# A change to a kernel

A Trainium2 kernel in raw Bass. Each change is traced through the code before it is run; then its result is given, and at the end why.

## The inputs

The reference program's inputs, by name, type and shape:

~~~text
x: float32 [32, 112, 256]
ctx_768: float32 [32, 375, 192]
L0_xattn_Wq: float32 [256, 1024]
L0_xattn_Wkv: float32 [192, 2048]
L0_xattn_Wproj: float32 [1024, 256]
L0_xattn_bproj: float32 [256]
L0_ffn_gate_w: float32 [256, 8]
L0_ffn_gate_up_w: float32 [8, 256, 1024]
L0_ffn_down_w: float32 [8, 512, 256]
~~~

## The kernel

This version passes the check below. Parts that the changes do not touch are left out, as marked.

~~~python
from contextlib import ExitStack
import numpy as np
import concourse.bass as bass
from concourse import mybir
from concourse.alu_op_type import AluOpType as ALU
F32 = mybir.dt.float32
F32R = mybir.dt.float32r
BF16 = mybir.dt.bfloat16
I32 = mybir.dt.int32
U32 = mybir.dt.uint32
ACT = mybir.ActivationFunctionType
AX = mybir.AxisListType
B, LQ, C = 32, 112, 256
LKV, CTX = 375, 192
H, DK = 16, 64
HD = H * DK
P = 128
NP = B // 2
KT, KR = 3, LKV // 3
LKE = LKV + 1
NJ = HD // P
HB = H // 2
# ... lines 23 to 28 stand in the diff
assert CAP == TOK
STRIDE = CAP + P
NT = (2 * TOK + E * (P - 1)) // P
# ... lines 32 to 37 stand in the diff
        out += [("xT", 0), ("xT", 1)]
    if step % 2 == 1:
        out.append(("K", step // 2))
        if odd:
            out.append(("q", step // 2))
    if step in (2, 4, 6):
        out.append(("V", (1, step // 2 - 1)))
    if step in (10, 12, 14):
# ... lines 46 to 56 left out
class Ahead:
    def __init__(self, i):
        self.items = START if i is None else LAST if isinstance(i, int) and i == NP - 1 else PAIR
        k = 0 if i is None else i
        base = 0 if i is None else 1
        self.first = i is None
# ... lines 63 to 84 left out
def known(v):
    return isinstance(v, int)
def there(v, end):
    return not known(v) or 0 <= v < end
def over_pairs(eng, body, first=1, end=NP - 1, tail=True):
# ... lines 90 to 97 left out
def over_tiles(body_of, eng):
    body_of(0)
    with eng.Fori(1, NT // 4) as i:
        body_of(i)
    body_of(NT // 4)
def row_at(t, b):
    return t[:, b, :] if known(b) else t[:, bass.ds(b, 1), :].rearrange("p o k -> p (o k)")
def dram_at(t, b):
# ... lines 106 to 113 stand in the diff
        stack.enter_context(nc.sbuf_tensor("arena", [P, size // 4], F32))
        place = {"at": base + 64}
        def sb(name, shape, dt):
            bytes_ = int(np.prod(shape[1:])) * (2 if dt == BF16 else 4)
            t = nc.alloc_sbuf_tensor_at(name, shape, dt, offset=place["at"])
            place["at"] += (bytes_ + 31) // 32 * 32
            assert place["at"] <= base + size, name
            return t
        def sem(name):
            return stack.enter_context(nc.semaphore(name))
        ident = sb("ident", [P, P], F32)
        before = sb("before", [LQ, LQ], BF16)
        ones = sb("ones", [LQ, P], BF16)
        iota_e = sb("iota_e", [P, E], F32)
        le_mask = sb("le_mask", [P, E, E], F32)
# ... lines 129 to 144 stand in the diff
        WqH = sb("WqH", [P, 2, HD], F32R)
        WqL = sb("WqL", [P, 2, HD], F32R)
        WkvH = sb("WkvH", [P, 2 * HD], F32R)
# ... lines 148 to 157 stand in the diff
        yB = sb("yB", [P, 2, LKE], F32R)
        K_h = sb("K_h", [P, NJ, LKE], F32R)
        K_l = sb("K_l", [P, NJ, LKE], F32R)
        q_h = sb("q_h", [P, NJ, 2 * LQ], F32R)
        q_l = sb("q_l", [P, NJ, 2 * LQ], F32R)
# ... lines 163 to 175 stand in the diff
        stat1 = sb("stat1", [LQ, 2, 6], F32)
        mv1 = sb("mv1", [LQ, 2, 2], F32)
        std1 = sb("std1", [LQ, 2, 2], F32)
# ... lines 179 to 185 stand in the diff
        minus_half = sb("minus_half", [LQ, 2], F32)
        hnT = sb("hnT", [P, 2, LQ], F32)
        neg_top = sb("neg_top", [LQ, 1], F32)
        gates = sb("gates", [LQ, E], F32)
        top = sb("top", [LQ, E], F32)
        top_i = sb("top_i", [LQ, E], U32)
        top_f = sb("top_f", [LQ, 2], F32)
# ... lines 193 to 196 left out
        rank2 = sb("rank2", [LQ, 2], F32)
        bin_row = sb("bin_row", [LQ, 2, 2], I32)
        top_sum = sb("top_sum", [LQ, 1], F32)
        inv_top = sb("inv_top", [LQ, 1], F32)
        part1_end = place["at"]
        wd_at = base + size - E * FJ * C * 4
# ... lines 203 to 223 stand in the diff
        cum = sb("cum", [P, E], F32)
        cum_ex = sb("cum_ex", [P, E], F32)
        t_te = sb("t_te", [P, NT, E], F32)
        t_tc = sb("t_tc", [P, NT, E], F32)
# ... lines 228 to 236 stand in the diff
        down_ps = banks[6:8]
        raw_in = [sem(f"raw_in{k}") for k in range(2)]
        small_in = sem("small_in")
        consts = sem("consts")
        passed = sem("passed")
# ... lines 242 to 251 left out
        pv_made = sem("pv_made")
# ... lines 253 to 257 left out
        st2, ag2, eps2, rs2, hn_done = sem("st2"), sem("ag2"), sem("eps2"), sem("rs2"), sem("hn_done")
# ... lines 259 to 261 left out
        onehot_done, chosen_done = sem("onehot_done"), sem("chosen_done")
# ... lines 263 to 287 stand in the diff
            def load_y(b, slot):
                rows = ctx_in[b:b + 1] if known(b) else ctx_in[bass.ds(b, 1)]
                rows = rows.rearrange("o (k p) c -> p (o k) c", p=KR)
                sp.dma_start(y_sb[:, slot, :, 0:CTX], rows).then_inc(y_in[slot], 16)
                sp.dma_start(y_sb[:, slot, :, CTX:2 * P], rows[:, :, P:CTX]).then_inc(y_in[slot], 16)
            def load_x(pair):
                rows = x[bass.ds(2 * pair, 2)] if not known(pair) else x[2 * pair:2 * pair + 2]
                sp.dma_start(x_sb[:], rows.rearrange("b q c -> q b c")).then_inc(x_in, 16)
            sp.sem_inc(x2_out[1], 16)
# ... lines 297 to 302 left out
            sp.dma_start(gw[:], gate_w.rearrange("(k p) e -> p k e", p=P)).then_inc(small_in, 16)
            sp.dma_start(bias[:], bproj.rearrange("(o c) -> o c", o=1).to_broadcast([LQ, C])).then_inc(small_in, 16)
# ... lines 305 to 311 left out
            sp.wait_ge(xn_done, 2)
# ... lines 313 to 322 stand in the diff
                    sp.wait_ge(w_lo, 4)
                    sp.dma_start(Wgu[:, 0, 1].bitcast(F32),
                                 gate_up_w[0].rearrange("(k p) n -> p k n", p=P)).then_inc(wgu_raw[0], 16)
                    sp.dma_start(Wd[:, early:E].rearrange("p e k n -> p (e k) n"),
                                 down_w[early:E].rearrange("e (k p) n -> p (e k) n", p=P)).then_inc(wd_early, 16)
                for odd in (0, 1):
                    b = 2 * i + odd
                    if there(b, B):
                        if not known(b) or b >= 2:
                            sp.wait_ge(xb_done, b - 1)
                        sp.dma_start(x_res[:, odd, :], dram_at(x, b)).then_inc(xres_in[odd], 16)
# ... lines 334 to 343 left out
            sp.wait_ge(plan, N_PLAN)
            sp.wait_ge(counts_made, B)
            sp.wait_ge(gates_done, B)
            sp.wait_ge(x2_out[0], 16 * NP)
            sp.wait_ge(x2_out[1], 16 * NP + 16)
            sp.wait_ge(scattered[0], 32 * NP)
            sp.wait_ge(scattered[1], 32 * NP)
            sp.wait_ge(pads_out, 16 * E)
            sp.wait_ge(idle_out, 16 * IDLE)
            def load_rows(t, slot):
# ... lines 354 to 392 stand in the diff
            pool.memset(le_mask[:], 1.0).then_inc(consts, 1)
            pool.memset(minus_half[:], -0.5).then_inc(consts, 1)
            pool.memset(running[:], 0.0).then_inc(consts, 1)
            pool.memset(tile_expert[:], 0).then_inc(consts, 1)
            for t in (yA_h, yA_l, yB):
                pool.memset(t[:, :, LKV:LKE].bitcast(F32), 0.0).then_inc(consts, 1)
            pool.iota(iota_e[:], [[1, E]], base=0, channel_multiplier=0,
                      allow_small_or_imprecise_dtypes=True).then_inc(consts, 1)
            pool.iota(iota_tile[:], [[P, CAP // P]], base=0, channel_multiplier=0,
                      allow_small_or_imprecise_dtypes=True).then_inc(consts, 1)
            pool.iota(iota_t[:], [[1, NT]], base=0, channel_multiplier=0,
                      allow_small_or_imprecise_dtypes=True).then_inc(consts, 1)
            pool.iota(iota_p[:], [[STRIDE, E]], base=0, channel_multiplier=1,
                      allow_small_or_imprecise_dtypes=True).then_inc(consts, 1)
# ... lines 407 to 412 stand in the diff
                               pattern=[[1, E], [-1, E]], channel_multiplier=0).then_inc(consts, 1)
            def norm_x(pair):
                pool.wait_ge(ag1, 2 * pair + 2)
                pool.sem_inc(passed, 1)
                pool.tensor_scalar(std1[:, :, 0], mv1[:, :, 1], EPS, None, ALU.add).then_inc(eps1, 1)
# ... lines 418 to 423 left out
                pool.sem_inc(passed, 1)
                for r in range(2):
                    pool.tensor_scalar(xn[:, r, :], x_sb[:, r, :], mv1[:, r, 0:1], std1[:, r, 1:2],
                                       ALU.subtract, ALU.mult).then_inc(xn_done, 1)
# ... lines 428 to 443 stand in the diff
                    if there(b, B):
# ... lines 445 to 448 left out
                            pool.wait_ge(x2_done, b - 1)
# ... lines 450 to 455 stand in the diff
                        pool.tensor_scalar(std2[:, 0:1], mv2[:, 1:2], EPS, None, ALU.add).then_inc(eps2, 1)
                        pool.wait_ge(eps2, b)
                        pool.tensor_tensor(std2[:, 1:2], std2[:, 0:1], minus_half[:, 0:1], ALU.pow).then_inc(rs2, 1)
                        if not known(b) or b >= 3:
# ... lines 460 to 495 stand in the diff
                act.wait_ge(raw_in[slot], 16 * loads)
                nc.scalar.mul(dst, raw[:, slot, :], scale).then_inc(w_hi, 1)
            def evacuate(a, k):
                odd, step, kind, arg = a.items[k]
                src = A_ps[a.bank(k)]
                act.wait_ge(made, a.made(k))
                if kind == "V":
                    half, t = arg
                    nc.scalar.copy(V[:, t, half * 512:half * 512 + 512], src[0:KR, :]).then_inc(v_done, 1)
# ... lines 505 to 526 left out
            def pair(i):
                a = Ahead(i) if there(i, NP) else None
                for odd in (0, 1):
                    b = 2 * i + odd
                    for s in range(H):
# ... lines 532 to 536 left out
                        if there(g, B * H):
# ... lines 538 to 540 left out
                            nc.scalar.activation(prob[:, s % 2, :], S_ps[s % 2][0:LQ, 0:LKV], ACT.Exp,
                                                 bias=neg_max[:, s % 2:s % 2 + 1],
# ... lines 543 to 545 left out
                        if s % 2 == 1 and there(g - 1, B * H):
                            act.wait_ge(probT_made, g)
# ... lines 548 to 553 stand in the diff
                            act.wait_ge(OT_made, n + 1)
                            nc.scalar.copy(OT_h[:, 4 * half:4 * half + 4, :].rearrange("p j q -> p (j q)"),
                                           C_ps[:, 0:4 * LQ]).then_inc(OT_hi, 1)
                        for k in items[1:]:
                            evacuate(a, k)
                        if s == 13 and there(b - 1, B):
# ... lines 560 to 565 stand in the diff
            act.wait_ge(x2_out[0], 16 * NP)
# ... lines 567 to 578 stand in the diff
            hi_of_rows(0, 0)
            def four_tiles(i):
                for k in range(4):
                    t = 4 * i + k
                    if there(t, NT):
                        act.wait_ge(gate_made, t + 1)
                        if not known(t) or t >= 1:
                            act.wait_ge(hid_done, t)
                        nc.scalar.activation(silu[:], gate_ps[k % 2][:], ACT.Silu).then_inc(silu_done, 1)
                    if there(t + 1, NT):
                        hi_of_rows(t + 1, (k + 1) % 2)
                    if there(t - 1, NT):
# ... lines 591 to 597 stand in the diff
            def norm_x(pair):
# ... lines 599 to 601 left out
                for r in range(2):
                    nc.vector.bn_stats(stat1[:, r, :], x_sb[:, r, :]).then_inc(st1, 1)
                for r in range(2):
                    dve.wait_ge(st1, 2 * pair + 1 + r)
                    dve.sem_inc(passed, 1)
                    nc.vector.bn_aggr(mv1[:, r, :], stat1[:, r, :]).then_inc(ag1, 1)
            def low_part(a, k):
                odd, step, kind, arg = a.items[k]
# ... lines 610 to 649 left out
            def normalise(n, k):
                dve.wait_ge(inv_done, n + 1)
                dve.wait_ge(pv_made, HB * n + HB)
                nc.vector.tensor_tensor(O_sb[:, k * 512:k * 512 + 512].rearrange("p (h d) -> p h d", h=HB),
                                        O_ps[0:LQ, :].rearrange("p (h d) -> p h d", h=HB),
                                        inv_sum[:].unsqueeze(2).to_broadcast([LQ, HB, DK]),
                                        ALU.mult).then_inc(O_done, 1)
            def residual(i, b, slot):
# ... lines 658 to 661 left out
                nc.vector.tensor_tensor(x2[:, slot, :], C_ps[0:LQ, 0:C], x_bias[:, slot, :], ALU.add).then_inc(x2_done, 1)
# ... lines 663 to 670 stand in the diff
                nc.vector.max(top[:], gates[:]).then_inc(top_done, 1)
# ... lines 672 to 678 stand in the diff
                dve.wait_ge(topf_done, b + 1)
                nc.vector.tensor_tensor(onehot[:], iota_e[0:LQ, :].unsqueeze(1).to_broadcast([LQ, 2, E]),
                                        top_f[:].unsqueeze(2).to_broadcast([LQ, 2, E]),
                                        ALU.is_equal).then_inc(onehot_done, 1)
                dve.wait_ge(tsum_done, b + 1)
                nc.vector.reciprocal(inv_top[:], top_sum[:]).then_inc(tinv_done, 1)
# ... lines 685 to 691 stand in the diff
                dve.wait_ge(binat_done, b + 1)
                nc.vector.tensor_tensor(running[:], C_ps[:, E:2 * E], running[:], ALU.add).then_inc(running_done, 1)
                nc.vector.tensor_tensor(picked[:], onehot[:], bin_at[:].unsqueeze(1).to_broadcast([LQ, 2, E]),
                                        ALU.mult).then_inc(picked_done, 1)
                dve.wait_ge(picked_done, b + 1)
                nc.vector.tensor_reduce(rank2[:], picked[:], AX.X, ALU.add).then_inc(rank_done, 1)
# ... lines 698 to 705 stand in the diff
                    b = 2 * i + odd
                    for s in range(H):
                        g = H * b + s
# ... lines 709 to 712 left out
                        if there(g, B * H):
                            dve.wait_ge(scores_made, g + 1)
# ... lines 715 to 721 stand in the diff
                            invert_sums(2 * b, 0)
                        if s == 1 and there(b - 2, B):
                            assign(b - 2, odd)
                        items = a.at(odd, s) if a else []
                        for k in items[:1]:
                            low_part(a, k)
                        if s % 2 == 0 and there(g - 1, B * H):
                            dve.wait_ge(probT_made, g)
                            if not known(g) or g >= 3:
                                dve.wait_ge(pv_made, g - 2)
                            nc.vector.tensor_copy(probT[:, 1, :], PT_ps[1][0:KR, 0:KT * LQ]).then_inc(probT_odd, 1)
                        if s in (3, 11) and there(b - (s == 3), B):
                            half = int(s == 3)
                            dve.wait_ge(OT_hi, 2 * (b - half) + half + 1)
                            nc.vector.tensor_tensor(OT_l[:, 4 * half:4 * half + 4, :].rearrange("p j q -> p (j q)"),
# ... lines 737 to 744 stand in the diff
                        if s == 12 and not odd and (not known(i) or i + 1 < NP):
                            norm_x(i + 1)
                        if there(b - 1, B):
                            if s == 13:
                                dve.wait_ge(logits_made, b)
                                nc.vector.tensor_reduce(neg_top[:], C_ps[0:LQ, 0:E], AX.X, ALU.max,
# ... lines 751 to 757 left out
            def step(ins):
                done[0] += 1
# ... lines 760 to 766 stand in the diff
            step(nc.vector.tensor_reduce(n_tiles[:], t_cmp[:], AX.X, ALU.add))
            step(nc.vector.tensor_tensor(t_ee[:], n_tiles[:].unsqueeze(1).to_broadcast([P, E, E]), le_mask[:], ALU.mult))
            step(nc.vector.tensor_reduce(cum[:], t_ee[:], AX.X, ALU.add))
            step(nc.vector.tensor_tensor(cum_ex[:], cum[:], n_tiles[:], ALU.subtract))
            step(nc.vector.tensor_tensor(t_te[:], cum[:].unsqueeze(1).to_broadcast([P, NT, E]),
                                         iota_t[:].unsqueeze(2).to_broadcast([P, NT, E]), ALU.is_le))
            step(nc.vector.tensor_reduce(e_of[:], t_te[:], AX.X, ALU.add))
            step(nc.vector.tensor_tensor(t_tc[:], t_te[:], cum[:].unsqueeze(1).to_broadcast([P, NT, E]), ALU.mult))
            step(nc.vector.tensor_reduce(prev[:], t_tc[:], AX.X, ALU.max))
            step(nc.vector.tensor_tensor(within[:], iota_t[:], prev[:], ALU.subtract))
# ... lines 777 to 796 stand in the diff
                    if there(t - 1, NT):
                        dve.wait_ge(hidT_made, t)
# ... lines 799 to 825 stand in the diff
            def split_product(dst, pairs):
                todo = [(w, m) for wh, wl, mh, ml in pairs for w, m in ((wh, mh), (wh, ml), (wl, mh))]
                for n, (w, m) in enumerate(todo):
                    last = mm(dst, w, m, start=n == 0, stop=n == len(todo) - 1)
                return last
            def make(a, k, pair):
                odd, step, kind, arg = a.items[k]
# ... lines 833 to 842 left out
                if kind == "yT":
                    slot = 0 if step < 0 else odd
                    pe.wait_ge(y_in[slot], 32 * (1 if a.first else pair + 2))
                    for t in range(KT):
                        last = nc.tensor.transpose(dst[:, t * KR:t * KR + KR], y_sb[:, slot, t, arg * P:arg * P + P],
# ... lines 848 to 915 left out
            def weigh(a, i, odd, s, g):
# ... lines 917 to 927 left out
                for t in range(KT):
                    last = mm(O_ps[0:LQ, head % HB * DK:head % HB * DK + DK], probT[:, k, t * LQ:t * LQ + LQ],
                              V[:, t, head * DK:head * DK + DK], start=t == 0, stop=t == KT - 1)
                last.then_inc(pv_made, 1)
            def turn_O(half):
                for j in range(4):
                    last = nc.tensor.transpose(C_ps[:, j * LQ:j * LQ + LQ],
                                               O_sb[:, (4 * half + j) * P:(4 * half + j) * P + P], ident[0:LQ, 0:LQ])
                last.then_inc(OT_made, 1)
            def after_attention(b, s, odd):
# ... lines 938 to 947 left out
                if s == 5 and there(b - 1, B):
# ... lines 949 to 951 left out
                    split_product(C_ps[0:LQ, 0:C], [(OT_h[:, j, :], OT_l[:, j, :], WpH[:, j, :], WpL[:, j, :])
                                                    for j in range(NJ)]).then_inc(proj_made, 1)
                if s == 8 and there(b - 1, B):
# ... lines 955 to 961 stand in the diff
                    pe.wait_ge(O_done, 2 * b + 1)
# ... lines 963 to 965 left out
                if s == 13 and there(b - 1, B):
# ... lines 967 to 971 left out
                    for t in range(2):
                        last = mm(C_ps[0:LQ, 0:E], hnT[:, t, :], gw[:, t, :], start=t == 0, stop=t == 1)
# ... lines 974 to 995 left out
            def turn_rows(i, t, slot):
                pe.wait_ge(h_in_ld[slot], 16 * (i + 1))
                for j in range(2):
                    last = nc.tensor.transpose(hT_ps[:, j * P:j * P + P], h_in[:, slot, j * P:j * P + P], ident[:])
# ... lines 1000 to 1010 left out
            def four_tiles(i):
                experts = experts_from(i, -1, 4) + experts_from(i, 3, 1)
                for k in range(4):
                    t = 4 * i + k
# ... lines 1015 to 1021 stand in the diff
                    if there(t - 1, NT):
                        pe.wait_ge(hid_done, t)
                        if not known(t) or t >= 2:
                            pe.wait_ge(hidT_done, t - 1)
                        for j in range(FJ):
                            last = nc.tensor.transpose(hidT_ps[:, j * P:j * P + P], hid[:, j * P:j * P + P], ident[:])
                        last.then_inc(hidT_made, 1)
                    if there(t + 1, NT):
                        turn_rows(i if k < 3 else i + 1, t + 1, (k + 1) % 4)
                    if there(t, NT):
                        if not known(t) or t >= 2:
                            pe.wait_ge(hid_done, t - 1)
                        hidden(up_ps[k % 2][:], e, k % 2, 1).then_inc(up_made, 1)
                    if there(t - 1, NT):
                        pe.wait_ge(hidT_done, t)
                        if known(t) and t == 1:
                            pe.wait_ge(wd_early, 16)
                            pe.wait_ge(wd_in, 16)
                        if not known(t) or t >= 3:
                            pe.wait_ge(y_done, t - 2)
                        for j in range(FJ):
                            last = mm(down_ps[(k + 1) % 2][:, 0:C], hidT[:, j, :], Wd[:, experts[k], j, :],
                                      start=j == 0, stop=j == FJ - 1)
                        last.then_inc(down_made, 1)
# ... lines 1046 to 1061 left out
~~~

## The check

Each version is built for the chip and then run in the instruction-level simulator with its race detector on. The run must end, and the outputs must be finite and agree with the reference within bounds. A version can fail by a data race, a semaphore race, a deadlock, NaN or inf, wrong values, a read of memory that it has not written, or a refusal by the build. The simulator fills memory that was never written with NaN and refuses most reads of bytes that still belong to an earlier tile. The race detector takes semaphore waits and drains, with what follows from them, as order. Queue order serves between TensorE's matmuls and transposes, except in the row-tile case below; on another engine it does not order a compute instruction's write after an earlier compute instruction's read, whatever the distance. It also counts as data races, when nothing orders them, two engines on one PSUM bank and 32-partition quadrant, reads included; two matmuls from different row tiles of one tiling mode into one bank and quadrant; and two Pool instructions in which different Q7 cores both read or both write the same 16 partitions, the cores being counted from each operand's start partition. A wait on an engine's compute instruction covers its earlier compute instructions. Most reads of SBUF or PSUM bytes last written under another tensor's name are refused, padding included.

## Change 1, to the kernel above

~~~diff
--- before.py
+++ after.py
@@ -23,6 +23,7 @@
 CT = CTX - P
 EPS = 1e-5
 SCALE = DK ** -0.5
+G = 4
 E, FF = 8, 512
 TOK = B * LQ
 CAP = TOK // P * P
@@ -32,6 +33,7 @@
 assert NT % 4 == 3
 IDLE = NT - 2 * TOK // P
 FJ = FF // P
+W = C + 2
 def ahead(odd, step):
     out = []
     if step == 0 and odd:
@@ -106,8 +108,8 @@
     return t[b] if known(b) else t[bass.ds(b, 1)].rearrange("o q c -> (o q) c")
 def attention_and_experts(nc, x, ctx_in, Wq, Wkv, Wproj, bproj, gate_w, gate_up_w, down_w, out):
     x2_dram = nc.dram_tensor("x2_scratch", [B, LQ, C], F32).ap()
-    bins = nc.dram_tensor("bins", [E * STRIDE + IDLE * P, C], F32).ap()
-    y_dram = nc.dram_tensor("expert_rows", [NT * P, C], F32).ap()
+    bins = nc.dram_tensor("bins", [E * STRIDE + IDLE * P, W], F32).ap()
+    y_dram = nc.dram_tensor("expert_rows", [2 * TOK + (E + IDLE) * P, C], F32).ap()
     with ExitStack() as stack:
         base = (nc.sbuf_base + 63) // 64 * 64
         size = (nc.sbuf_usable_end - base) // 64 * 64 - 64
@@ -129,16 +131,13 @@
         iota_tile = sb("iota_tile", [P, CAP // P], F32)
         iota_t = sb("iota_t", [P, NT], F32)
         iota_p = sb("iota_p", [P, E], F32)
-        zero = sb("zero", [P, C], F32)
         running = sb("running", [P, E], F32)
-        choice = sb("choice", [LQ, B, 2], F32)
-        rank = sb("rank", [LQ, B, 2], F32)
-        share = sb("share", [LQ, B, 2], F32)
-        row_of = sb("row_of", [LQ, B, 2], I32)
         tile_row = sb("tile_row", [P, NT], I32)
         tile_expert = sb("tile_expert", [P, NT + 5], I32)
-        row_now = sb("row_now", [LQ, 4, 2], I32)
         pad_row = sb("pad_row", [P, E], I32)
+        dest = sb("dest", [LQ, 2], F32)
+        dest_now = sb("dest_now", [P, 4], I32)
+        share_now = sb("share_now", [P, 4], F32)
         wgu_at = place["at"]
         raw = sb("raw", [P, 2, 2 * 2 * FF], F32)
         shared_from = place["at"]
@@ -148,10 +147,6 @@
         WkvL = sb("WkvL", [P, 2 * HD], F32R)
         WkvT = sb("WkvT", [P, 2 * HD], F32R)
         WkvU = sb("WkvU", [CT, 2 * HD], F32R)
-        WpH = sb("WpH", [P, NJ, C], F32R)
-        WpL = sb("WpL", [P, NJ, C], F32R)
-        gw = sb("gw", [P, 2, E], F32)
-        bias = sb("bias", [LQ, C], F32)
         y_sb = sb("y_sb", [KR, 2, KT, 2 * P], F32)
         yA_h = sb("yA_h", [P, 2, LKE], F32R)
         yA_l = sb("yA_l", [P, 2, LKE], F32R)
@@ -163,13 +158,18 @@
         V = sb("V", [KR, KT, HD], F32)
         prob = sb("prob", [LQ, 2, LKV], F32)
         probT = sb("probT", [KR, 2, KT * LQ], F32)
+        x_sb = sb("x_sb", [LQ, 2, C], F32)
+        assert place["at"] >= shared_from + (E - 1) * 2 * 2 * 2 * FF * 4
+        WpH = sb("WpH", [P, NJ, C], F32R)
+        WpL = sb("WpL", [P, NJ, C], F32R)
+        gw = sb("gw", [P, 2, E], F32)
+        bias = sb("bias", [LQ, C], F32)
         neg_max = sb("neg_max", [LQ, 2], F32)
         row_sum = sb("row_sum", [LQ, 2, HB], F32)
         inv_sum = sb("inv_sum", [LQ, HB], F32)
         O_sb = sb("O_sb", [LQ, HD], F32)
         OT_h = sb("OT_h", [P, NJ, LQ], F32R)
         OT_l = sb("OT_l", [P, NJ, LQ], F32R)
-        x_sb = sb("x_sb", [LQ, 2, C], F32)
         xn = sb("xn", [LQ, 2, C], F32)
         xT_h = sb("xT_h", [P, 2, 2 * LQ], F32R)
         xT_l = sb("xT_l", [P, 2, 2 * LQ], F32R)
@@ -179,7 +179,8 @@
         x_res = sb("x_res", [LQ, 2, C], F32)
         x_bias = sb("x_bias", [LQ, 2, C], F32)
         x2 = sb("x2", [LQ, 2, C], F32)
-        hn = sb("hn", [LQ, 2, C], F32)
+        hn = sb("hn", [LQ, 2, 2, W], F32)
+        pad_rows = sb("pad_rows", [P, E, W], F32)
         stat2 = sb("stat2", [LQ, 6], F32)
         mv2 = sb("mv2", [LQ, 2], F32)
         std2 = sb("std2", [LQ, 2], F32)
@@ -203,21 +204,18 @@
         early = -(-(part1_end - wd_at) // (FJ * C * 4))
         place["at"] = wgu_at
         Wgu = sb("Wgu", [P, E, 2, 2, 2 * FF], F32R)
-        h_in = sb("h_in", [P, 4, C], F32)
+        scratch_at = place["at"]
+        h_in = sb("h_in", [P, 4, W], F32)
         hT_h = sb("hT_h", [P, 2, 2, P], F32R)
         hT_l = sb("hT_l", [P, 2, 2, P], F32R)
         silu = sb("silu", [P, FF], F32)
         hid = sb("hid", [P, FF], F32)
         hidT = sb("hidT", [P, FJ, P], F32)
         y_out = sb("y_out", [P, 2, C], F32)
-        g_rows = sb("g_rows", [LQ, 4, 2, C], F32)
-        g_x = sb("g_x", [LQ, 4, C], F32)
-        g_sum = sb("g_sum", [LQ, 4, C], F32)
-        g_out = sb("g_out", [LQ, 4, C], F32)
         assert place["at"] <= wd_at
         place["at"] = wd_at
         Wd = sb("Wd", [P, E, FJ, C], F32)
-        place["at"] = shared_from
+        place["at"] = scratch_at
         t_cmp = sb("t_cmp", [P, E, CAP // P], F32)
         n_tiles = sb("n_tiles", [P, E], F32)
         t_ee = sb("t_ee", [P, E, E], F32)
@@ -228,9 +226,11 @@
         e_of = sb("e_of", [P, NT], F32)
         prev = sb("prev", [P, NT], F32)
         within = sb("within", [P, NT], F32)
-        t_be = sb("t_be", [LQ, 2 * B, E], F32)
-        t_bc = sb("t_bc", [LQ, 2 * B, E], F32)
-        first_tile = sb("first_tile", [LQ, 2 * B], F32)
+        place["at"] = shared_from
+        g_rows = sb("g_rows", [LQ, 2, 2, G, C], F32)
+        g_x = sb("g_x", [LQ, 2, G, C], F32)
+        g_sum = sb("g_sum", [LQ, 2, G, C], F32)
+        g_out = sb("g_out", [LQ, 2, G, C], F32)
         banks = [stack.enter_context(nc.psum_tensor(f"bank{k}", [P, 512], F32)) for k in range(8)]
         S_ps, PT_ps, A_ps, O_ps, C_ps = banks[0:2], banks[2:4], banks[4:6], banks[6], banks[7]
         gate_ps, up_ps, hT_ps, hidT_ps = banks[0:2], banks[2:4], banks[4], banks[5]
@@ -263,25 +263,27 @@
         counts_made, binat_done, running_done = sem("counts_made"), sem("binat_done"), sem("running_done")
         picked_done, rank_done, row_done = sem("picked_done"), sem("rank_done"), sem("row_done")
         tsum_done, tinv_done = sem("tsum_done"), sem("tinv_done")
-        kept = sem("kept")
+        hn_twin = sem("hn_twin")
+        kept, next_dest = sem("kept"), sem("next_dest")
         scattered = [sem("scattered0"), sem("scattered1")]
+        pads_ready = sem("pads_ready")
         idle_out, pads_out = sem("idle_out"), sem("pads_out")
         plan = sem("plan")
         wd_early, wd_in = sem("wd_early"), sem("wd_in")
         wgu_raw = [sem(f"wgu_raw{e}") for e in range(E)]
-        wgu_hi, wgu_lo = sem("wgu_hi"), sem("wgu_lo")
+        wgu_hi, wgu_hi0 = sem("wgu_hi"), sem("wgu_hi0")
+        wgu_lo = [sem("wgu_lo_pool"), sem("wgu_lo_dve")]
+        dest_done = sem("dest_done")
         h_in_ld = [sem(f"h_in{k}") for k in range(4)]
         hT_made, hT_hi, hT_lo = sem("hT_made"), sem("hT_hi"), sem("hT_lo")
         gate_made, up_made, silu_done, hid_done = sem("gate_made"), sem("up_made"), sem("silu_done"), sem("hid_done")
         hidT_made, hidT_done, down_made, y_done = sem("hidT_made"), sem("hidT_done"), sem("down_made"), sem("y_done")
         y_store = [sem("y_store0"), sem("y_store1")]
-        g_in = [sem(f"g_in{k}") for k in range(4)]
-        gx_in = [sem(f"gx_in{k}") for k in range(4)]
-        row_ready = sem("row_ready")
+        g_in = [sem(f"g_in{k}") for k in range(2)]
         gsum_done, gout_done = sem("gsum_done"), sem("gout_done")
-        out_store = [sem(f"out_store{k}") for k in range(4)]
-        N_CONSTS = 18
-        N_PLAN = 18
+        out_store = [sem(f"out_store{k}") for k in range(2)]
+        N_CONSTS = 19
+        N_PLAN = 14
         block = stack.enter_context(nc.Block())
         @block.sync
         def _(sp):
@@ -313,10 +315,10 @@
             load_x(1)
             sp.wait_ge(made, a.made([k for k, it in enumerate(START) if it[2:] == ("yT", 1)][1]))
             load_y(3, 1)
-            sp.wait_ge(consts, 1)
+            sp.wait_ge(pads_ready, 1)
             for k in range(IDLE):
                 r = E * STRIDE + k * P
-                sp.dma_start(bins[r:r + P, :], zero[:]).then_inc(idle_out, 16)
+                sp.dma_start(bins[r:r + P, :], pad_rows[:, k, :]).then_inc(idle_out, 16)
             def pair(i):
                 a = Ahead(i)
                 if known(i) and i == NP - 2:
@@ -354,39 +356,39 @@
                 r = sp.value_load(tile_row[0:1, t:t + 1] if known(t) else tile_row[0:1, bass.ds(t, 1)],
                                   min_val=0, max_val=E * STRIDE + (IDLE - 1) * P)
                 sp.dma_start(h_in[:, slot, :], bins[bass.ds(r, P), :]).then_inc(h_in_ld[slot], 16)
-            def load_x2(b, slot):
-                sp.dma_start(g_x[:, slot, :], dram_at(x2_dram, b)).then_inc(gx_in[slot], 16)
             for t in range(3):
                 load_rows(t, t)
-            for b in range(4):
-                load_x2(b, b)
             def four_tiles(i):
                 for k in range(4):
                     t = 4 * i + k
                     if there(t + 3, NT):
                         if not known(t) or t >= 1:
                             sp.wait_ge(hT_made, t)
+                            sp.wait_ge(dest_done, t)
                         load_rows(t + 3, (k + 3) % 4)
-                    if there(t - 1, NT):
-                        sp.wait_ge(y_done, t)
-                        rows = y_dram[(t - 1) * P:t * P, :] if known(t) else y_dram[bass.ds(t * P - P, P), :]
-                        sp.dma_start(rows, y_out[:, (k + 1) % 2, :]).then_inc(y_store[(k + 1) % 2], 16)
             over_tiles(four_tiles, sp)
-            def last_four(i):
-                for k in range(4):
-                    b = 4 * i + k
-                    sp.wait_ge(gout_done, b + 1)
-                    sp.dma_start(dram_at(out, b), g_out[:, k, :]).then_inc(out_store[k], 16)
-                    if not known(i) or i < B // 4 - 1:
-                        load_x2(b + 4, k)
-            with sp.Fori(0, B // 4 - 1) as i:
-                last_four(i)
-            last_four(B // 4 - 1)
-            for k in range(4):
-                sp.wait_ge(out_store[k], 16 * (B // 4))
+            for k in range(2):
+                sp.wait_ge(y_store[k], 16 * ((NT + 1 - k) // 2))
+            def of(t, step):
+                return t[step * G * LQ:step * G * LQ + G * LQ, :].rearrange("(b q) c -> q b c", q=LQ)
+            x2_rows, out_rows = (t.rearrange("b q c -> (b q) c") for t in (x2_dram, out))
+            for n in range(B // G + 1):
+                if n < B // G:
+                    if n >= 2:
+                        sp.wait_ge(gout_done, n - 1)
+                    sp.dma_start(g_x[:, n % 2], of(x2_rows, n)).then_inc(g_in[n % 2], 16)
+                    for k in range(2):
+                        sp.dma_start(g_rows[:, n % 2, k], of(y_dram[k * TOK:k * TOK + TOK, :], n)).then_inc(g_in[n % 2], 16)
+                if n >= 1:
+                    sp.wait_ge(gout_done, n)
+                    sp.dma_start(of(out_rows, n - 1), g_out[:, (n - 1) % 2]).then_inc(out_store[(n - 1) % 2], 16)
+            for k in range(2):
+                sp.wait_ge(out_store[k], 16 * (B // G // 2))
         @block.gpsimd
         def _(pool):
-            pool.memset(zero[:], 0.0).then_inc(consts, 1)
+            pool.memset(pad_rows[:], 0.0).then_inc(consts, 1)
+            pool.iota(dest[:], [[TOK, 2]], base=0, channel_multiplier=1,
+                      allow_small_or_imprecise_dtypes=True).then_inc(consts, 1)
             pool.memset(ident[:], 0.0).then_inc(consts, 1)
             pool.memset(before[:], 1.0).then_inc(consts, 1)
             pool.memset(ones[:], 1.0).then_inc(consts, 1)
@@ -407,6 +409,8 @@
             pool.wait_ge(consts, N_CONSTS - 3)
             pool.affine_select(out=ident[:], in_=ident[:], compare_op=ALU.not_equal, fill=1.0, base=0,
                                pattern=[[-1, P]], channel_multiplier=1).then_inc(consts, 1)
+            pool.iota(pad_rows[:, 0:IDLE, C:C + 1], [[P, IDLE], [1, 1]], base=2 * TOK + E * P, channel_multiplier=1,
+                      allow_small_or_imprecise_dtypes=True).then_inc(pads_ready, 1)
             pool.affine_select(out=before[:], in_=before[:], compare_op=ALU.is_gt, fill=0.0, base=0,
                                pattern=[[1, LQ]], channel_multiplier=-1).then_inc(consts, 1)
             pool.affine_select(out=le_mask[:], in_=le_mask[:], compare_op=ALU.is_ge, fill=0.0, base=0,
@@ -428,16 +432,15 @@
             norm_x(0)
             def scatter(b, slot):
                 pool.wait_ge(row_done, b + 1)
+                pool.wait_ge(hn_twin, b + 1)
+                pool.wait_ge(kept, 2 * b + 2)
                 pool.sem_inc(passed, 1)
                 for k in range(2):
                     pool.indirect_dma_start(bins, bass.IndirectOffsetOnAxis(ap=bin_row[:, slot, k:k + 1], axis=0),
-                                            hn[:, slot, :], None).then_inc(scattered[slot], 16)
-            def split_expert(e):
-                pool.wait_ge(wgu_raw[e], 16)
-                pool.tensor_copy(Wgu[:, e, 0], Wgu[:, e, 1].bitcast(F32)).then_inc(wgu_hi, 1)
-                pool.wait_ge(wgu_hi, e + 1)
+                                            hn[:, slot, k, :], None).then_inc(scattered[slot], 16)
+            def lo_of_expert(e):
                 pool.tensor_tensor(Wgu[:, e, 1], Wgu[:, e, 1].bitcast(F32), Wgu[:, e, 0].bitcast(F32),
-                                   ALU.subtract).then_inc(wgu_lo, 1)
+                                   ALU.subtract).then_inc(wgu_lo[0], 1)
             def pair(i):
                 for odd in (0, 1):
                     b = 2 * i + odd
@@ -450,6 +453,9 @@
                         pool.tensor_tensor(x_bias[:, odd, :], x_res[:, odd, :], bias[:], ALU.add).then_inc(xb_done, 1)
                     if there(b - 2, B):
                         scatter(b - 2, odd)
+                    if known(i) and i == NP and not odd:
+                        pool.wait_ge(wgu_hi, 1)
+                        lo_of_expert(1)
                     if there(b - 1, B):
                         pool.wait_ge(ag2, b)
                         pool.sem_inc(passed, 1)
@@ -460,36 +466,36 @@
                             pool.wait_ge(scattered[1 - odd], 32 * (i - 1 + odd))
                         pool.wait_ge(rs2, b)
                         pool.sem_inc(passed, 1)
-                        pool.tensor_scalar(hn[:, 1 - odd, :], x2[:, 1 - odd, :], mv2[:, 0:1], std2[:, 1:2],
-                                           ALU.subtract, ALU.mult).then_inc(hn_done, 1)
+                        for k, signal in enumerate((hn_done, hn_twin)):
+                            pool.tensor_scalar(hn[:, 1 - odd, k, 0:C], x2[:, 1 - odd, :], mv2[:, 0:1], std2[:, 1:2],
+                                               ALU.subtract, ALU.mult).then_inc(signal, 1)
                     if not odd and (not known(i) or i + 1 < NP):
                         norm_x(i + 1)
                     if known(i) and i == NP - 1 and not odd:
-                        split_expert(0)
+                        pool.wait_ge(wgu_raw[0], 16)
+                        pool.tensor_copy(Wgu[:, 0, 0], Wgu[:, 0, 1].bitcast(F32)).then_inc(wgu_hi0, 1)
+                        pool.wait_ge(wgu_hi0, 1)
+                        lo_of_expert(0)
+                        pool.wait_ge(idle_out, 16 * IDLE)
+                        pool.iota(pad_rows[:, :, C:C + 1], [[P, E], [1, 1]], base=2 * TOK, channel_multiplier=1,
+                                  allow_small_or_imprecise_dtypes=True).then_inc(pads_ready, 1)
             over_pairs(pool, pair, 2)
             pool.wait_ge(plan, 1)
+            pool.wait_ge(pads_ready, 2)
             for e in range(E):
                 pool.indirect_dma_start(bins, bass.IndirectOffsetOnAxis(ap=pad_row[:, e:e + 1], axis=0),
-                                        zero[:], None).then_inc(pads_out, 16)
-            for e in range(1, E):
-                split_expert(e)
-            for k in range(2):
-                pool.wait_ge(y_store[k], 16 * ((NT + 1 - k) // 2))
-            def last_four(i):
-                for s in range(4):
-                    b = 4 * i + s
-                    if not known(i) or i > 0:
-                        pool.wait_ge(g_in[s], 32 * i)
-                        pool.wait_ge(gout_done, b - 3)
-                    pool.tensor_copy(row_now[:, s, :], row_at(row_of, b)).then_inc(row_ready, 1)
-                    pool.wait_ge(row_ready, b + 1)
-                    pool.sem_inc(passed, 1)
-                    for k in range(2):
-                        pool.indirect_dma_start(g_rows[:, s, k, :], None, y_dram,
-                                                bass.IndirectOffsetOnAxis(ap=row_now[:, s, k:k + 1], axis=0)).then_inc(g_in[s], 16)
-            last_four(0)
-            with pool.Fori(1, B // 4) as i:
-                last_four(i)
+                                        pad_rows[:, e, :], None).then_inc(pads_out, 16)
+            def four_tiles(i):
+                for k in range(4):
+                    t = 4 * i + k
+                    if there(t - 1, NT):
+                        pool.wait_ge(y_done, t)
+                        pool.wait_ge(dest_done, t)
+                        pool.sem_inc(passed, 1)
+                        pool.indirect_dma_start(
+                            y_dram, bass.IndirectOffsetOnAxis(ap=dest_now[:, (k + 3) % 4:(k + 3) % 4 + 1], axis=0),
+                            y_out[:, (k + 1) % 2, :], None).then_inc(y_store[(k + 1) % 2], 16)
+            over_tiles(four_tiles, pool)
         @block.scalar
         def _(act):
             def hi_of_weight(dst, slot, loads, scale=1.0):
@@ -548,6 +554,11 @@
                             if not known(g) or g >= 3:
                                 act.wait_ge(pv_made, g - 2)
                             nc.scalar.copy(probT[:, 0, :], PT_ps[0][0:KR, 0:KT * LQ]).then_inc(probT_even, 1)
+                        if known(i) and i == NP and not odd and s == 1:
+                            act.wait_ge(pv_made, B * H)
+                            for e in range(1, E):
+                                act.dma_start(Wgu[:, e, 1].bitcast(F32),
+                                              gate_up_w[e].rearrange("(k p) n -> p k n", p=P)).then_inc(wgu_raw[e], 16)
                         if s in (3, 11) and there(b - (s == 3), B):
                             half = s == 3
                             n = 2 * (b - half) + half
@@ -560,6 +571,10 @@
                             act.wait_ge(top_neg, b)
                             nc.scalar.activation(gates[:], C_ps[0:LQ, 0:E], ACT.Exp,
                                                  bias=neg_top[:, 0:1]).then_inc(gates_done, 1)
+                        if known(i) and i == NP and not odd and s in (3, 13):
+                            for e in (1, 2, 3, 4) if s == 3 else (5, 6, 7):
+                                act.wait_ge(wgu_raw[e], 16)
+                                nc.scalar.copy(Wgu[:, e, 0], Wgu[:, e, 1].bitcast(F32)).then_inc(wgu_hi, 1)
             over_pairs(act, pair)
             act.wait_ge(plan, N_PLAN)
             act.wait_ge(counts_made, B)
@@ -567,12 +582,9 @@
             act.wait_ge(x2_out[1], 16 * NP + 16)
             act.wait_ge(scattered[0], 32 * NP)
             act.wait_ge(scattered[1], 32 * NP)
-            act.wait_ge(h_in_ld[2], 16)
+            act.wait_ge(pads_out, 16 * E)
             act.dma_start(Wd[:, 0:early].rearrange("p e k n -> p (e k) n"),
                           down_w[0:early].rearrange("e (k p) n -> p (e k) n", p=P)).then_inc(wd_in, 16)
-            for e in range(1, E):
-                act.dma_start(Wgu[:, e, 1].bitcast(F32),
-                              gate_up_w[e].rearrange("(k p) n -> p k n", p=P)).then_inc(wgu_raw[e], 16)
             def hi_of_rows(t, slot):
                 act.wait_ge(hT_made, t + 1)
                 nc.scalar.copy(hT_h[:, slot].rearrange("p k n -> p (k n)"), hT_ps[:, 0:2 * P]).then_inc(hT_hi, 1)
@@ -591,7 +603,9 @@
                         act.wait_ge(down_made, t)
                         if not known(t) or t >= 3:
                             act.wait_ge(y_store[(k + 1) % 2], 16 * (2 * i + (k - 1) // 2))
-                        nc.scalar.copy(y_out[:, (k + 1) % 2, :], down_ps[(k + 1) % 2][:, 0:C]).then_inc(y_done, 1)
+                        act.wait_ge(dest_done, t)
+                        nc.scalar.mul(y_out[:, (k + 1) % 2, :], down_ps[(k + 1) % 2][:, 0:C],
+                                      share_now[:, (k + 3) % 4:(k + 3) % 4 + 1]).then_inc(y_done, 1)
             over_tiles(four_tiles, act)
         @block.vector
         def _(dve):
@@ -663,8 +677,15 @@
                 dve.wait_ge(x2_done, b + 1)
                 nc.vector.bn_stats(stat2[:], x2[:, slot, :]).then_inc(st2, 1)
                 dve.wait_ge(st2, b + 1)
+                if not known(b) or b >= 1:
+                    dve.wait_ge(hn_twin, b)
                 dve.sem_inc(passed, 1)
                 nc.vector.bn_aggr(mv2[:], stat2[:]).then_inc(ag2, 1)
+            def lo_of_experts(first, end):
+                for e in range(first, end):
+                    dve.wait_ge(wgu_hi, e)
+                    nc.vector.tensor_tensor(Wgu[:, e, 1], Wgu[:, e, 1].bitcast(F32), Wgu[:, e, 0].bitcast(F32),
+                                            ALU.subtract).then_inc(wgu_lo[1], 1)
             def choose(b):
                 dve.wait_ge(gates_done, b + 1)
                 dve.sem_inc(passed, 1)
@@ -672,7 +693,7 @@
                 dve.wait_ge(top_done, b + 1)
                 dve.sem_inc(passed, 1)
                 nc.vector.max_index(top_i[:], top[:], gates[:]).then_inc(topi_done, 1)
-            def mark(b):
+            def mark(b, slot):
                 dve.wait_ge(topi_done, b + 1)
                 nc.vector.tensor_copy(top_f[:], top_i[:, 0:2]).then_inc(topf_done, 1)
                 nc.vector.tensor_reduce(top_sum[:], top[:, 0:2], AX.X, ALU.add).then_inc(tsum_done, 1)
@@ -685,7 +706,10 @@
                 dve.wait_ge(onehot_done, b + 1)
                 nc.vector.tensor_tensor(chosen[:], onehot[:, 0, :], onehot[:, 1, :], ALU.add).then_inc(chosen_done, 1)
                 dve.wait_ge(tinv_done, b + 1)
-                nc.vector.tensor_scalar(row_at(share, b), top[:, 0:2], inv_top[:, 0:1], None, ALU.mult).then_inc(kept, 1)
+                nc.vector.tensor_scalar(hn[:, slot, :, C + 1], top[:, 0:2], inv_top[:, 0:1], None, ALU.mult).then_inc(kept, 1)
+                dve.wait_ge(next_dest, b)
+                nc.vector.tensor_copy(hn[:, slot, :, C], dest[:]).then_inc(kept, 1)
+                nc.vector.tensor_scalar(dest[:], dest[:], float(LQ), None, ALU.add).then_inc(next_dest, 1)
             def assign(b, slot):
                 dve.wait_ge(counts_made, b + 1)
                 nc.vector.tensor_tensor(bin_at[:], C_ps[0:LQ, 0:E], running[0:LQ, :], ALU.add).then_inc(binat_done, 1)
@@ -698,8 +722,6 @@
                 dve.wait_ge(rank_done, b + 1)
                 nc.vector.scalar_tensor_tensor(bin_row[:, slot, :], top_f[:], float(STRIDE), rank2[:],
                                                ALU.mult, ALU.add).then_inc(row_done, 1)
-                nc.vector.tensor_copy(row_at(rank, b), rank2[:]).then_inc(kept, 1)
-                nc.vector.tensor_copy(row_at(choice, b), top_f[:]).then_inc(kept, 1)
             def pair(i):
                 a = Ahead(i) if there(i, NP) else None
                 for odd in (0, 1):
@@ -715,7 +737,7 @@
                             nc.vector.tensor_reduce(neg_max[:, s % 2:s % 2 + 1], S_ps[s % 2][0:LQ, 0:LKV],
                                                     AX.X, ALU.max, negate=True).then_inc(max_done, 1)
                         if s == 15 and there(b - 1, B):
-                            mark(b - 1)
+                            mark(b - 1, 1 - odd)
                         if s == 1 and there(b - 1, B):
                             invert_sums(2 * b - 1, 1)
                         if s == 9 and there(b, B):
@@ -737,8 +759,12 @@
                                                     C_ps[:, 0:4 * LQ],
                                                     OT_h[:, 4 * half:4 * half + 4, :].rearrange("p j q -> p (j q)").bitcast(F32),
                                                     ALU.subtract).then_inc(OT_lo, 1)
+                        if known(i) and i == NP and not odd and s == 3:
+                            lo_of_experts(2, 4)
                         if s == 5 and there(b - 1, B):
                             residual(i, b - 1, 1 - odd)
+                            if known(b) and b == B:
+                                lo_of_experts(4, 5)
                         if s == 8 and there(b - 1, B):
                             dve.wait_ge(hnT_made, b)
                             nc.vector.tensor_copy(hnT[:].rearrange("p k q -> p (k q)"), C_ps[:, 0:2 * LQ]).then_inc(hnT_done, 1)
@@ -760,7 +786,6 @@
                 ins.then_inc(plan, 1)
                 dve.wait_ge(plan, done[0])
             dve.wait_ge(running_done, B)
-            dve.wait_ge(kept, 3 * B)
             step(nc.vector.tensor_tensor(pad_row[:], iota_p[:], running[:], ALU.add))
             step(nc.vector.tensor_tensor(t_cmp[:], running[:].unsqueeze(2).to_broadcast([P, E, CAP // P]),
                                          iota_tile[:].unsqueeze(1).to_broadcast([P, E, CAP // P]), ALU.is_gt))
@@ -777,20 +802,20 @@
             step(nc.vector.tensor_scalar(within[:], within[:], float(P), None, ALU.mult))
             step(nc.vector.scalar_tensor_tensor(tile_row[:], e_of[:], float(STRIDE), within[:], ALU.mult, ALU.add))
             step(nc.vector.tensor_scalar(tile_expert[:, 1:NT + 1], e_of[:], float(E - 1), None, ALU.min))
-            choices = choice[:].rearrange("p b k -> p (b k)")
-            step(nc.vector.tensor_tensor(t_be[:], choices.unsqueeze(2).to_broadcast([LQ, 2 * B, E]),
-                                         iota_e[0:LQ, :].unsqueeze(1).to_broadcast([LQ, 2 * B, E]), ALU.is_equal))
-            step(nc.vector.tensor_tensor(t_bc[:], t_be[:], cum_ex[0:LQ, :].unsqueeze(1).to_broadcast([LQ, 2 * B, E]), ALU.mult))
-            step(nc.vector.tensor_reduce(first_tile[:], t_bc[:], AX.X, ALU.add))
-            step(nc.vector.scalar_tensor_tensor(row_of[:].rearrange("p b k -> p (b k)"), first_tile[:], float(P),
-                                                rank[:].rearrange("p b k -> p (b k)"), ALU.mult, ALU.add))
             assert done[0] == N_PLAN
+            lo_of_experts(5, E)
             def lo_of_rows(t, slot):
                 dve.wait_ge(hT_hi, t + 1)
                 nc.vector.tensor_tensor(hT_l[:, slot].rearrange("p k n -> p (k n)"), hT_ps[:, 0:2 * P],
                                         hT_h[:, slot].rearrange("p k n -> p (k n)").bitcast(F32),
                                         ALU.subtract).then_inc(hT_lo, 1)
+            def keep_dest(t, i, slot):
+                if not known(t) or t >= 4:
+                    dve.wait_ge(y_store[slot % 2], 16 * i)
+                nc.vector.tensor_copy(dest_now[:, slot:slot + 1], h_in[:, slot, C:C + 1])
+                nc.vector.tensor_copy(share_now[:, slot:slot + 1], h_in[:, slot, C + 1:C + 2]).then_inc(dest_done, 1)
             lo_of_rows(0, 0)
+            keep_dest(0, 0, 0)
             def four_tiles(i):
                 for k in range(4):
                     t = 4 * i + k
@@ -799,27 +824,20 @@
                         nc.vector.tensor_copy(hidT[:].rearrange("p j n -> p (j n)"), hidT_ps[:]).then_inc(hidT_done, 1)
                     if there(t + 1, NT):
                         lo_of_rows(t + 1, (k + 1) % 2)
+                        keep_dest(t + 1, 2 * i + (k - 3) // 2 + 1, (k + 1) % 4)
                     if there(t, NT):
                         dve.wait_ge(silu_done, t + 1)
                         dve.wait_ge(up_made, t + 1)
                         nc.vector.tensor_tensor(hid[:], up_ps[k % 2][:], silu[:], ALU.mult).then_inc(hid_done, 1)
             over_tiles(four_tiles, dve)
-            def last_four(i):
-                for s in range(4):
-                    b = 4 * i + s
-                    dve.wait_ge(gx_in[s], 16 * (i + 1))
-                    dve.wait_ge(g_in[s], 32 * (i + 1))
-                    w = row_at(share, b)
-                    nc.vector.scalar_tensor_tensor(g_sum[:, s, :], g_rows[:, s, 0, :], w[:, 0:1], g_x[:, s, :],
-                                                   ALU.mult, ALU.add).then_inc(gsum_done, 1)
-                    dve.wait_ge(gsum_done, b + 1)
-                    if not known(i) or i > 0:
-                        dve.wait_ge(out_store[s], 16 * i)
-                    nc.vector.scalar_tensor_tensor(g_out[:, s, :], g_rows[:, s, 1, :], w[:, 1:2], g_sum[:, s, :],
-                                                   ALU.mult, ALU.add).then_inc(gout_done, 1)
-            last_four(0)
-            with dve.Fori(1, B // 4) as i:
-                last_four(i)
+            for n in range(B // G):
+                k = n % 2
+                dve.wait_ge(g_in[k], 48 * (n // 2 + 1))
+                nc.vector.tensor_tensor(g_sum[:, k], g_x[:, k], g_rows[:, k, 0], ALU.add).then_inc(gsum_done, 1)
+                dve.wait_ge(gsum_done, n + 1)
+                if n >= 2:
+                    dve.wait_ge(out_store[k], 16 * (n // 2))
+                nc.vector.tensor_tensor(g_out[:, k], g_sum[:, k], g_rows[:, k, 1], ALU.add).then_inc(gout_done, 1)
         @block.tensor
         def _(pe):
             mm = nc.tensor.matmul
@@ -955,7 +973,7 @@
                     pe.wait_ge(x2_done, b)
                     pe.wait_ge(hn_done, b)
                     for t in range(2):
-                        last = nc.tensor.transpose(C_ps[:, t * LQ:t * LQ + LQ], hn[:, 1 - odd, t * P:t * P + P],
+                        last = nc.tensor.transpose(C_ps[:, t * LQ:t * LQ + LQ], hn[:, 1 - odd, 0, t * P:t * P + P],
                                                    ident[0:LQ, 0:LQ])
                     last.then_inc(hnT_made, 1)
                 if s == 11 and there(b, B):
@@ -1015,7 +1033,9 @@
                     if there(t, NT):
                         e = experts[k + 1]
                         pe.wait_ge(hT_lo, t + 1)
-                        pe.wait_ge(wgu_lo, e + 1)
+                        if known(t) and t == 0:
+                            pe.wait_ge(wgu_lo[0], 2)
+                            pe.wait_ge(wgu_lo[1], E - 2)
                         if not known(t) or t >= 2:
                             pe.wait_ge(silu_done, t - 1)
                         hidden(gate_ps[k % 2][:], e, k % 2, 0).then_inc(gate_made, 1)
~~~

### Trace

1. The hunks in order.
- Constants: G = 4 and W = 258. `bins` gets W columns; `y_dram` becomes 2*TOK + (E+IDLE)*P rows.
- SBUF: `zero`, `choice`, `rank`, `share`, `row_of`, `row_now` go. `dest`, `dest_now`, `share_now`, `pad_rows` come. `hn` becomes [LQ,2,2,W]. WpH, WpL, gw, bias move behind `x_sb`. Plan scratch moves to `scratch_at`, the g_ buffers to `shared_from`.
- Semaphores: `hn_twin`, `next_dest`, `pads_ready`, `wgu_hi0`, `dest_done` and a `wgu_lo` pair; N_CONSTS is 19, N_PLAN 14.
- SP: idle rows come from `pad_rows`; expert stores leave SP; the last phase is four batches per step.
- Pool: pad and dest iotas, twin normalisation, experts 0 and 1, scatter of `y_out`.
- ACT: loads and hi parts of experts 1 to 7; output scaled by `share_now`.
- DVE: lo parts of experts 2 to 7, share and dest in `mark`, `keep_dest`, final sums.
- PE: `hn` index and first-tile waits.

2. Do the constants add up? TOK = 3584, NT = 8184//128 = 63, IDLE = 63-56 = 7. One memset left, and one memset plus one iota came, so consts goes 18 to 19; the pad iota uses `pads_ready`. Three affine_selects follow `consts, N_CONSTS - 3`. The plan loses four steps, 18 to 14. All agree.

3. Space. Relative to `wgu_at`, raw is 16384 and the part through `x_sb` ends near 139136, against the assert's 16384 + 7*16384 = 131072. The rest of part 1 brings roughly 197 KB with the prefix, inside about 208 KiB. Expert scratch is 131072..147488, well below `wd_at`. The plan scratch takes roughly 6.5 KB from 131072, on dead V, prob and probT bytes. No refusal appears here.

4. Pad rows. Is `pad_rows` rewritten while a DMA still reads it? First iota, `pads_ready` 1, SP wait, seven DMAs, `idle_out` 112; then `pool.wait_ge(idle_out, 16 * IDLE)` precedes the second iota. Columns become 7168 + 128e + p; idle tiles hold 8192 + 128k + p, up to 9087. `y_dram` has 7168 + 15*128 = 9088 rows, so every destination is inside and unique.

5. Early weights. ACT issues loads of experts 1 to 7 after `act.wait_ge(pv_made, B * H)`. The last odd prob tile is copied by DVE at s = 0 of pair NP, so PE reaches that count without ACT passing s = 1. These bytes cover dead weights, K, q and V, and end at 131072. ACT raises `wgu_hi` 1 to 7 in expert order; Pool waits 1 for expert 1, DVE waits e for expert e. DVE adds 2 + 1 + 3 = 6 = E-2 and Pool adds 2 to its own. No cycle appears: the s = 3 conversions sit after that step's OT_hi copy, and DVE reaches s = 3 without needing later ACT work.

6. Twin normalisation. Could mv2 be overwritten while the second Pool op reads it? `dve.wait_ge(hn_twin, b)` sits before `bn_aggr`, and both reads precede that increment, so no.

7. `hn` columns C and C+1. Does `mark(b-1, 1-odd)` overwrite a slot that a scatter still reads? Pool waits `scattered[1 - odd], 32 * (i - 1 + odd)` before writing `hn` for batch b-1. For b = 4, i = 2, odd = 0: slot 1, one earlier batch, 32. PE transposes after `hn_done`, and logits, gates and top follow before mark, so DVE inherits that wait. The scatter itself waits `kept, 2 * b + 2`: two increments per batch, 2 for batch 0, 64 for batch 31. The counts fit.

8. `dest`. The lines in `mark` are:
`dve.wait_ge(next_dest, b)`
`nc.vector.tensor_copy(hn[:, slot, :, C], dest[:]).then_inc(kept, 1)`
`nc.vector.tensor_scalar(dest[:], dest[:], float(LQ), None, ALU.add).then_inc(next_dest, 1)`
Batch 0: the wait for 0 passes, the copy reads dest = k*3584 + q, and the next instruction writes the same [LQ,2] bytes as + 112. Batch 1 waits `next_dest` 1, which orders the earlier write before this read. Batch 31 waits 31 likewise.
What orders the write after the copy's read? The wait stands in front of the copy. `kept` is incremented by the copy, but DVE does not wait for it before the `tensor_scalar`; only Pool waits on it, in scatter. Nothing printed lies between the two instructions.
The check states that queue order on an engine other than TensorE does not order a write after an earlier read. The Trainium skill's VectorE page also warns that the DRAIN between two ops is a start-to-start gap and not a visibility fence.

9. Does the kernel elsewhere rely on that order? In `assign`, `running` is read into `bin_at`, and `dve.wait_ge(binat_done, b + 1)` stands before `running` is written. The same shape with `dest` lacks its wait. The pair is therefore an unordered write after read on DVE, met at batch 0 and at every batch after.

10. Expert loop. `keep_dest` reuses slot t%4. For t = 4 (i = 0, k = 3) its argument is 0 + 0 + 1 = 1, so it waits y_store[0] 16, the scatter of tile 0. For t = 5 it is 2 - 2 + 1 = 1, on y_store[1]; t = 7 gives 2. `dest_now` has no increment, but `dest_done` on the following copy covers it. SP waits `dest_done, t` before loading over the slot of tile t-1. ACT waits y_store before rewriting `y_out`. This closes.

11. Tail. SP waits y_store 16*32 and 16*31, 63 scatters in all. Each g_in slot gets 48 per step, DVE waits 48*(n//2+1), and slot reuse waits `gout_done, n - 1`. B//G = 8 steps give four stores per slot, 64. The g_ buffers lie on Wgu, whose last PE reads come before those scatters. Closed.

12. Weighing. Layout, counts, destinations and the new overlays hold on the printed lines. The missing order between the `dest` copy and the in-place update in `mark` stands on every schedule and is met at batch 0, before the expert phase. On values alone the result would probably be right, since the copy starts first. The forecast is that the race detector reports a data race on `dest`.

Verdict before the run: it fails with a data race (chance of passing: 8 in 100).

### Result

The version passed the check.

## Why change 1 passed

A near version failed with a data race:

~~~text
RaceCondition: Single-core race (core 0)
WRITE(mv2_105) without proper synchronization with prior op READ(mv2_105) which is Pool instruction #39, but this WRITE is only synchronized with Pool instructions through #38.
Prior Instruction I-608 :  PL TensorScalarPtr out=[dt.float32@hn_102_set+258:[[1032, 112], [1, 256]]] in=[dt.float32@x2_101_set:[[512, 112], [1, 256]], dt.float32@mv2_105_set:[[2, 112], [1, 1]], dt.float32@std2_106_set+1:[[2, 112], [1, 1]]] op0=AluOpType.subtract reverse0=False op1=AluOpType.mult reverse1=False apply_transpose=False is_tensor_scalar_addr=False is_scalar_tensor_tensor=False is_tensor_tensor_scan=False negate_second_output=False  update:S[hn_twin]++1
[cut]
~~~

From that version to this one:

~~~diff
--- before.py
+++ after.py
@@ -205,4 +205,5 @@
         place["at"] = wgu_at
         Wgu = sb("Wgu", [P, E, 2, 2, 2 * FF], F32R)
+        scratch_at = place["at"]
         h_in = sb("h_in", [P, 4, W], F32)
         hT_h = sb("hT_h", [P, 2, 2, P], F32R)
@@ -215,5 +216,5 @@
         place["at"] = wd_at
         Wd = sb("Wd", [P, E, FJ, C], F32)
-        place["at"] = shared_from
+        place["at"] = scratch_at
         t_cmp = sb("t_cmp", [P, E, CAP // P], F32)
         n_tiles = sb("n_tiles", [P, E], F32)
@@ -677,4 +678,6 @@
                 nc.vector.bn_stats(stat2[:], x2[:, slot, :]).then_inc(st2, 1)
                 dve.wait_ge(st2, b + 1)
+                if not known(b) or b >= 1:
+                    dve.wait_ge(hn_twin, b)
                 dve.sem_inc(passed, 1)
                 nc.vector.bn_aggr(mv2[:], stat2[:]).then_inc(ag2, 1)
~~~

The riskiest new read is of `mv2`. Each batch now has two Pool normalisations reading `mv2`, signalling `hn_done` and then `hn_twin`, before DVE's next `bn_aggr` overwrites it. The line `dve.wait_ge(hn_twin, b)` covers both, since the twin is the later.

The near version lacked that wait. Its message names a WRITE of `mv2`, likely the next `bn_aggr`, synchronised with Pool only through #38, while the prior reader is #39, the one with `update:S[hn_twin]++1`. That #38 is the `hn_done` normalisation is likely. In the old kernel a single Pool normalisation read `mv2` last, after the `eps2` instruction's read, and `hn_done`, reaching DVE through PE, covered both. The rule is in the message: synchronisation must reach the last reader.

The scratch move guards a second overlap. `shared_from` is `wgu_at` + 16384, where expert 1 of `Wgu` begins, and those weights now load before the plan runs. `scratch_at` lies past all eight experts. The near version still had the old placement, but its printed message names only `mv2`, so no fault from that placement is shown.

The unwaited pair on `dest` was accepted. No printed rule explains that.

On a chip. No chip run of this version is shown, and a pass in the simulator leaves that open.

The trace in hindsight. Steps 8 and 9 went wrong, and with them the forecast and verdict of step 12. `nc.vector.tensor_copy(hn[:, slot, :, C], dest[:])` followed by the in-place `dest` update was taken as a reported race. The check's sentence on queue order reads that way, yet the run passed. One possible reason is that the update itself reads `dest`; no printed line shows that the checker treats this so. Step 9 also assumed that the `binat_done` wait proves such a wait is needed; it proves only that one was written.

The skill warning cited in step 8 concerns a read after a write, as its measured cases show, so it did not bear on a write after a read. The VectorE page describes a next op that waits for the pipe to empty, but adds that one which is not held starts earlier, so it does not settle this pair either.

Step 3 is slightly off: the plan scratch sums to 6048 bytes and ends 32 bytes into `x_sb`, which is dead by then. Step 6 closed the real risk correctly.

To carry over. When a second reader on another engine is added to a buffer that is rewritten each batch, check that the writer's wait covers the last reader and not only the first. A measured read-after-write hazard is no evidence for a write-after-read one.
